# A change to a kernel

A Trainium2 kernel in raw Bass. Each change is traced through the code before it is run; then its result is given, and at the end why.

## The inputs

From the reference program:

~~~python
kernel_name = 'mk_perceiver_d2_seqx_r2_98d705'
~~~

The reference program's inputs, by name, type and shape:

~~~text
x: float32 [4, 128, 512]
ctx_1024: float32 [4, 2048, 512]
mask_1x1xSxS2_bk0: bool [1, 1, 128, 2048]
L0_xattn_Wq: float32 [512, 512]
L0_xattn_bq: float32 [512]
L0_xattn_Wk: float32 [512, 512]
L0_xattn_bk: float32 [512]
L0_xattn_Wv: float32 [512, 512]
L0_xattn_bv: float32 [512]
L0_xattn_Wo: float32 [512, 512]
L0_xattn_bo: float32 [512]
L0_attn_w_attn: float32 [512, 2056]
L0_attn_w_proj: float32 [1024, 512]
L0_attn_ln_w: float32 [64]
L0_ffn_rw1: float32 [512, 2048]
L0_ffn_rb1: float32 [2048]
L0_ffn_rw2: float32 [2048, 8]
L0_ffn_rb2: float32 [8]
L0_ffn_w1: float32 [8, 512, 2048]
L0_ffn_b1: float32 [8, 2048]
L0_ffn_w2: float32 [8, 2048, 512]
L0_ffn_b2: float32 [8, 512]
L1_xattn_Wq: float32 [512, 512]
L1_xattn_bq: float32 [512]
L1_xattn_Wk: float32 [512, 512]
L1_xattn_bk: float32 [512]
L1_xattn_Wv: float32 [512, 512]
L1_xattn_bv: float32 [512]
L1_xattn_Wo: float32 [512, 512]
L1_xattn_bo: float32 [512]
L1_xattn_gamma: float32 [512]
L1_xattn_beta: float32 [512]
L1_attn_ln_w: float32 [512]
L1_attn_ln_b: float32 [512]
L1_attn_tmk: float32 [512]
L1_attn_tmv: float32 [512]
L1_attn_tmr: float32 [512]
L1_attn_decay_w: float32 [512]
L1_attn_Wk: float32 [512, 512]
L1_attn_Wv: float32 [512, 512]
L1_attn_Wr: float32 [512, 512]
L1_attn_Wo: float32 [512, 512]
L1_ffn_router_w: float32 [512, 8]
L1_ffn_router_b: float32 [8]
L1_ffn_we_gate: float32 [8, 512, 512]
L1_ffn_we_up: float32 [8, 512, 512]
L1_ffn_we_down: float32 [8, 512, 512]
~~~

## The kernel

This version passes the check below. Parts that the changes do not touch are left out, as marked.

~~~python
from contextlib import ExitStack
import numpy as np
import concourse.bass as bass
from concourse import mybir
from concourse.alu_op_type import AluOpType as ALU
ACT = mybir.ActivationFunctionType
AX = mybir.AxisListType
F32 = mybir.dt.float32
F32R = mybir.dt.float32r
U8 = mybir.dt.uint8
U32 = mybir.dt.uint32
P = 128
D = 512
C = D // P
NB = 4
TOK = NB * P
KEYS = 2048
HEADS = 16
HD = D // HEADS
# ... lines 20 to 23 left out
NE = 8
HID = 2048
LN_EPS = 1e-5
NEG = -1e9
class Mem:
# ... lines 29 to 32 left out
    def sb(self, name, shape, dt=F32):
        return self.ctx.enter_context(self.nc.sbuf_tensor(f"{self.stage}_{name}", shape, dt))
# ... lines 35 to 42 left out
    def __init__(self, engine, sem, turn=0, per_turn=0):
        self.engine, self.sem, self.base, self.n = engine, sem, turn * per_turn, 0
# ... lines 45 to 52 left out
def f32(ap):
    return ap.bitcast(F32)
# ... lines 55 to 76 left out
def finish_rows(nc, dve, k, squared, n, twice=False):
# ... lines 78 to 107 left out
def stage_cross(nc, k, name, t, L, x, x_in, mask, norm, prefetch):
# ... lines 109 to 116 left out
    LAG = 2
# ... lines 118 to 121 left out
    with ExitStack() as ctx:
# ... lines 123 to 132 left out
        part, acc = m.sb("part", [P, 2, D]), m.sb("acc", [P, 2, D])
# ... lines 134 to 146 left out
        xn, xT, wqT = pr[:, 0], pr[:, 1], pt
# ... lines 148 to 154 left out
        var_done, std_done, xn_done, x_turned, xT_done = (sem(s) for s in ("var", "std", "xn_done", "x_turned", "xT_done"))
# ... lines 156 to 163 left out
        ps = k["ps"]
        S, TB, OB, KV = ps[0:4], ps[4:6], ps[6], ps[7]
# ... lines 166 to 174 left out
        if norm:
            gamma_row, beta_row = spare[:, 2, :], spare[:, 3, :]
            y = (spare[:, 0, :], spare[:, 1, :], spare[:, 3, :], pr[:, 0, 0, :])
            yvar, ystd, summed, squared = (sem(s) for s in ("yvar", "ystd", "summed", "squared"))
        with nc.Block() as block:
# ... lines 180 to 264 left out
            def _(pe):
# ... lines 266 to 280 left out
                def project_v(g, n):
# ... lines 282 to 288 left out
                    to = TB[at] if at < LAG else KV
# ... lines 290 to 309 left out
                def scores(u):
# ... lines 311 to 316 left out
                    for i, (q_part, k_part) in enumerate(((qhi, khi), (qhi, klo), (qlo, khi))):
                        for h in range(HPT):
                            rows = slice(h * HD, (h + 1) * HD)
# ... lines 320 to 425 left out
            def _(dve):
# ... lines 427 to 495 left out
                def keep_output(u):
# ... lines 497 to 503 left out
                    to = acc[:, b % 2, :] if i == 0 else part[:, i % 2, :]
# ... lines 505 to 516 left out
                def fold_max(g):
# ... lines 518 to 521 left out
                    new, here = low_run[:, i % 2, :], nmax[:, b % 2, i, :]
# ... lines 523 to 626 left out
            def _(act):
# ... lines 628 to 674 left out
                def keep_turned(u, n):
                    act.wait_ge(p_turned, T4 * u + n + 1)
                    after(act, pv_made, u)
                    nc.scalar.copy(pt[:, n, :], TB[1][:]).then_inc(pt_act, 1)
                def keep_output(u):
                    act.wait_ge(pv_made, u + 1)
                    nc.scalar.copy(oT[:, u % 2, :], OB[:, 0:P]).then_inc(oT_done, 1)
# ... lines 682 to 751 left out
def stage_retention(nc, k, t, x, x_out, slots, prefetch):
# ... lines 753 to 756 left out
    with ExitStack() as ctx:
# ... lines 758 to 766 left out
        xn = m.sb("xn", [P, NB, D])
        xT = m.sb("xT", [P, NB, C, P])
# ... lines 769 to 787 left out
        S = {}
# ... lines 789 to 794 left out
        ps, ps2 = k["ps"], k["ps2"]
# ... lines 796 to 799 left out
        with nc.Block() as block:
            @block.sync
            def _(sp):
# ... lines 803 to 817 left out
                if x_out is not None:
                    for b in range(NB):
                        sp.wait_ge(S["res"], b + 1)
                        sp.dma_start(x_out[b], x[:, b, :]).then_inc(S["stored"], 16)
                    sp.wait_ge(S["stored"], 16 * NB)
# ... lines 823 to 834 left out
            def _(pe):
                def turn_x(b):
                    pe.wait_ge(S["xn"], b + 1)
# ... lines 838 to 840 left out
                def project(b):
                    pe.wait_ge(S["xT"], b + 1)
# ... lines 843 to 881 left out
                def scores(b):
                    pe.wait_ge(S["qk_copied"], 3 * b + 3)
                    after(pe, S["num_read"], 4 * b)
                    pe.wait_ge(S["xT"], NB)
# ... lines 886 to 896 left out
                def numerators(b):
                    for i in range(4):
                        pe.wait_ge(S["squared"], 4 * b + (i + 1 if b == NB - 1 else 4))
# ... lines 900 to 948 left out
            def _(act):
                def keep_xT(b):
                    act.wait_ge(S["xturned"], b + 1)
                    nc.scalar.copy(xT[:, b].rearrange("p c t -> p (c t)"), ps[b][:]).then_inc(S["xT"], 1)
# ... lines 953 to 970 left out
                def keep_qk(b):
                    for i in range(3):
                        act.wait_ge(S["qk_turned"], 3 * b + i + 1)
                        dst = (qT if i < 2 else kT)[:, (i % 2) * 4:(i % 2 + 1) * 4, :].rearrange("p h t -> p (h t)")
                        nc.scalar.copy(dst, ps[4 + i % 2][:]).then_inc(S["qk_copied"], 1)
# ... lines 976 to 985 left out
                def squares(b):
                    act.wait_ge(S["r_ready"], b + 1)
                    nc.scalar.square(s_abs[:], u[:]).then_inc(S["squared"], 4)
                def keep_a_part(b, i):
                    act.wait_ge(S["a_turned"], 4 * b + i + 1)
                    nc.scalar.copy(aT[:, i * 4:(i + 1) * 4, :].rearrange("p h t -> p (h t)"), ps[4 + i % 2][:]).then_inc(S["a_copied"], 1)
# ... lines 992 to 994 left out
                def last_squares():
                    act.wait_ge(S["r_ready"], NB)
                    for i in range(4):
                        for h in range(4 * i, 4 * i + 4):
                            last = nc.scalar.activation(s_abs[:, h, :], u[:, h, :], ACT.Square, scale=ru[:, h:h + 1])
                        last.then_inc(S["squared"], 1)
# ... lines 1001 to 1011 left out
                def keep_y_half(b, i):
                    act.wait_ge(S["y_turned"], 2 * b + i + 1)
                    nc.scalar.copy(yT[:, i * 4:(i + 1) * 4, :].rearrange("p c t -> p (c t)"), ps[4 + i][:]).then_inc(S["y_copied"], 1)
# ... lines 1015 to 1063 left out
            def _(dve):
                s = Steps(dve, S["lstep"])
                def normalise(b):
                    nc.vector.tensor_scalar(xn[:, b, :], x[:, b, :], mv[:, b, 0:1], rstd[:, b:b + 1],
                                            ALU.subtract, ALU.mult).then_inc(S["xn"], 1)
# ... lines 1069 to 1147 left out
                def standardise(b, at, n):
# ... lines 1149 to 1159 left out
                    for i, four, num in groups:
                        nc.vector.tensor_tensor(yc[:, four, :], num[:, :, 0:RD],
                                                col[:, 2, four].unsqueeze(2).to_broadcast([P, 4, RD]), ALU.subtract).then_inc(S["num_read"], 1)
# ... lines 1163 to 1213 left out
def stage_experts(nc, k, name, t, x, x_out, xg, od, layer, prefetch):
    HT = HID // P if layer == 0 else C
    GR = HT // C
    MORE = (2 * TOK - 1) // P
# ... lines 1218 to 1220 left out
    first = layer == 0
    LATE = 2
    EARLY = NT - LATE
    names = ("L0_ffn_w1", "L0_ffn_w2") if first else ("L1_ffn_we_gate", "L1_ffn_we_up", "L1_ffn_we_down")
    KINDS = len(names)
# ... lines 1226 to 1231 left out
    else:
        stream = [(0, 0), (1, 0)]
        for g in range(1, NG):
            stream += [(0, g), (1, g), (2, g - 1)]
# ... lines 1236 to 1241 stand in the diff
        rows_in = big[:, 0:(NT - 1) * D].rearrange("p (i d) -> p i d", i=NT - 1)
        back = rows_in[:, 0:2 * NB, :]
        own = 3 if first else RW
# ... lines 1245 to 1247 left out
        whi = [m.sb(f"whi{i}", [P, 2, C * D], F32R) for i in range(KINDS)]
        wlo = [m.sb(f"wlo{i}", [P, 2, C * D], F32R) for i in range(KINDS)]
        xn, xT = m.sb("xn", [P, NB, D]), m.sb("xT", [P, C, TOK])
        xThi, xTlo = m.sb("xThi", [P, 2, C * P], F32R), m.sb("xTlo", [P, 2, C * P], F32R)
        hc, act_h = xT[:, 0:2, :], xT[:, 2:4, :]
        hhi, hlo = m.sb("hhi", [P, 2, C * P], F32R), m.sb("hlo", [P, 2, C * P], F32R)
        def xT_hi(c):
            return (xThi if c < 2 else xTlo)[:, c % 2, :]
        def xT_lo(c):
            return (hhi if c < 2 else hlo)[:, c % 2, :]
# ... lines 1258 to 1260 left out
        if first:
            rw1 = big[:].rearrange("p (g c h) -> p g c h", g=GR, c=C)
            rb1, hr = m.sb("rb1", [P, HT]), m.sb("hr", [P, HT, TOK])
# ... lines 1264 to 1266 left out
            b1, b1_more = m.sb("b1", [P, NE * HT]), m.sb("b1_more", [P, MORE, HT])
            b2, weT = m.sb("b2", [NE, D]), xn[0:NE, 3, :]
            we2, we = m.sb("we2", [P, NB, 2, NE]), m.sb("we", [P, NB, NE])
        else:
            raw = own_places
        RT = HT if first else C
# ... lines 1273 to 1281 stand in the diff
        kept_f, back_f, back_i = m.sb("kept_f", [P, NB, 2]), m.sb("back_f", [P, NB, 2]), m.sb("back_i", [P, NB * 2], U32)
        kept_prob = m.sb("kept_prob", [P, NB, 2])
        low_slot, low_next, low_prob = (m.sb(n, [P, NB, 2]) for n in ("low_slot", "low_next", "low_prob"))
# ... lines 1285 to 1290 left out
        before = m.sb("before", [P, P])
# ... lines 1292 to 1295 left out
        slot, slot2, slot3 = m.sb("slot", [P, NB, NE]), m.sb("slot2", [P, NB, NE]), m.sb("slot3", [P, NB, NE])
        slot_of, slot_f, slot_i = m.sb("slot_of", [P, NB, 2, NE]), m.sb("slot_f", [P, NB, 2]), m.sb("slot_i", [P, NB * 2], U32)
        owner, owner_f, owner_i = m.sb("owner", [P, MORE, NE]), m.sb("owner_f", [P, MORE]), m.sb("owner_i", [P, MORE], U32)
# ... lines 1299 to 1305 stand in the diff
        hi_done, lo_done = [m.sem(f"hi{i}") for i in range(KINDS)], [m.sem(f"lo{i}") for i in range(KINDS)]
        x_turned, xhi_done, xlo_done = m.sem("x_turned"), m.sem("xhi"), m.sem("xlo")
        hid_made, up_made, kept, h_turned, silu_done = (m.sem(n) for n in ("hid", "up", "kept", "h_turned", "silu"))
        hhi_done, hlo_done, out_made, out_kept = (m.sem(n) for n in ("hhi", "hlo", "out_made", "out_kept"))
# ... lines 1310 to 1313 left out
        ps = k["ps"]
        HB, TB, OB, XB = ps[0:2], ps[2:4], ps[4:6], ps[6]
# ... lines 1316 to 1318 left out
        with nc.Block() as block:
            @block.sync
            def _(sp):
# ... lines 1322 to 1331 left out
                if first:
# ... lines 1333 to 1344 left out
                    sp.wait_ge(s_["logits_made"], 1)
# ... lines 1346 to 1355 left out
                def load_owners():
                    sp.wait_ge(s_["owners"], 1)
                    for i in range(MORE):
                        owners[NE + i] = sp.value_load(owner_i[0:1, i:i + 1], min_val=0, max_val=NE - 1)
                        if first:
                            sp.dma_start(b1_more[:, i, :], t["L0_ffn_b1"][:, bass.ds(owners[NE + i] * HT, HT)]).then_inc(s_["b1_more"], 16)
                sp.wait_ge(s_["scattered"], 16 * 2 * NB)
                load_rows(0)
                for n in range(ahead, len(stream)):
                    if n == ahead + 3:
                        load_rows(1)
                    if n == ahead + 9:
                        sp.wait_ge(s_["late_turned"], LATE)
# ... lines 1369 to 1379 left out
                if x_out is not None:
                    for b in range(NB):
                        sp.wait_ge(s_["out"], b + 1)
                        sp.dma_start(x_out[b], x[:, b, :]).then_inc(s_["stored"], 16)
                    sp.wait_ge(s_["stored"], 16 * NB)
            @block.gpsimd
            def _(pool):
# ... lines 1387 to 1391 left out
                for to, pattern, base in ((number[:], [[1, NE]], 0), (first_slot[:], [[P, NE]], 0),
                                          (more_slot[:], [[-P, NE]], (NE - 1) * P), (full[:], [[0, NE], [P, 3]], P),
                                          (tile_no[:], [[1, MORE], [0, NE]], 0), (in_tile[:], [[1, P]], 0),
                                          (in_late[:], [[P, LATE], [1, P]], EARLY * P)):
                    nc.gpsimd.iota(to, pattern=pattern, base=base, channel_multiplier=0,
                                   allow_small_or_imprecise_dtypes=True).then_inc(s_["cut"], 1)
# ... lines 1398 to 1403 stand in the diff
                                                 in_=xn[:, i // 2, :], in_offset=None).then_inc(s_["scattered"], 16)
                pool.wait_ge(s_["probs"], 1)
# ... lines 1406 to 1412 left out
            def _(pe):
                for b in range(NB):
                    pe.wait_ge(s_["xn"], b + 1)
                    for c in range(C):
                        last = pe.transpose(ps[c][:, b * P:(b + 1) * P], xn[:, b, c * P:(c + 1) * P], k["ident"][:])
                        if b == NB - 1:
                            last.then_inc(s_["turned"], 1)
                def hidden(j):
# ... lines 1421 to 1424 left out
                    for c in range(C):
                        at = c * D + q * P
                        if j == 0:
                            pe.wait_ge(s_["xT"], c + 1)
                        last = three_products(pe, ps[4 + j % 2][:], whi[1][:, g % 2, at:at + P], wlo[1][:, g % 2, at:at + P],
                                              xT_hi(c), xT_lo(c), c == 0, c == C - 1)
                    last.then_inc(s_["h_made"], 1)
                def to_logits(rows, g, n):
# ... lines 1433 to 1440 stand in the diff
                if first:
                    for j in range(HT):
# ... lines 1443 to 1448 left out
                else:
                    pe.wait_ge(s_["wide"], 1)
# ... lines 1451 to 1457 stand in the diff
                pe.wait_ge(s_["cut"], 9)
                pe.wait_ge(s_["taken"], 1)
                pe.matmul(ps[6][:, 0:NB * NE], before[:], taken[:].rearrange("p b e -> p (b e)"), start=True, stop=False)
# ... lines 1461 to 1480 stand in the diff
                    pe.wait_ge(s_["late_kept"], LATE)
                    for b in range(NB):
                        last = pe.transpose(ps[7][0:NE, b * P:(b + 1) * P], we[:, b, :], k["ident"][:])
                    last.then_inc(s_["we_turned"], 1)
                def turn_late(l):
                    pe.wait_ge(s_["late_made"], l + 1)
                    for b in range(NB):
                        last = pe.transpose(LB[l][:, b * P:(b + 1) * P], late_of[:, l, b * P:(b + 1) * P], k["ident"][:])
                    last.then_inc(s_["late_turned"], 1)
                def join_late(l):
                    pe.wait_ge(out_kept, EARLY + l + 1)
                    if l == 0:
                        pe.wait_ge(s_["late_kept"], LATE)
                        pe.wait_ge(xlo_done, NT)
                        if first:
                            pe.wait_ge(s_["b_in"], 32)
                            pe.wait_ge(s_["weT"], 1)
                    for b in range(NB):
                        if first and l == 0:
                            pe.matmul(JB[b][:], weT[:, b * P:(b + 1) * P], b2[:], start=True, stop=False)
                        last = pe.matmul(JB[b][:], late_T[:, l, b * P:(b + 1) * P], ob[:, (EARLY + l) % 2, :],
                                         start=(l == 0 and not first), stop=(l == LATE - 1))
                        if l == LATE - 1:
                            last.then_inc(s_["y_made"], 1)
                def turn_x(i):
# ... lines 1506 to 1508 left out
                    after(pe, xlo_done, i)
                    for c in range(C):
                        last = pe.transpose(XB[:, c * P:(c + 1) * P], rows_in[:, i - 1, c * P:(c + 1) * P], k["ident"][:])
                    last.then_inc(x_turned, 1)
# ... lines 1513 to 1518 stand in the diff
                                              whi[kind][:, g % 2, c * D:(c + 1) * D], wlo[kind][:, g % 2, c * D:(c + 1) * D],
                                              c == 0, c == C - 1)
                    return last
                def turn_h(g):
# ... lines 1523 to 1527 left out
                    to = TB[g % 2] if first else TB[0]
                    for r in range(C):
                        last = pe.transpose(to[:, r * P:(r + 1) * P], hc[:, g % 2, r * P:(r + 1) * P], k["ident"][:])
                    last.then_inc(h_turned, 1)
                def contract(g):
                    i, j = g // GR, g % GR
                    pe.wait_ge(lo_done[KINDS - 1], g + 1)
                    pe.wait_ge(hlo_done, g + 1)
                    if j == 0:
                        after(pe, out_kept, i - 1)
                        if i == 1:
                            pe.wait_ge(s_["late_kept"], LATE)
                    for r in range(C):
                        last = three_products(pe, OB[i % 2][:], hhi[:, g % 2, r * P:(r + 1) * P], hlo[:, g % 2, r * P:(r + 1) * P],
                                              whi[KINDS - 1][:, g % 2, r * D:(r + 1) * D], wlo[KINDS - 1][:, g % 2, r * D:(r + 1) * D],
                                              j == 0 and r == 0, j == GR - 1 and r == C - 1)
# ... lines 1544 to 1555 stand in the diff
                            turn_x(g // GR + 1)
                        if g == NG + 1:
                            join_late(0)
# ... lines 1559 to 1562 left out
                else:
                    for g in range(NG + 1):
# ... lines 1565 to 1574 left out
                        if g == 0:
                            place_next()
                            for l in range(LATE):
# ... lines 1578 to 1584 left out
            def _(act):
                def high(kind, g):
                    n = place[kind, g]
# ... lines 1588 to 1590 left out
                    nc.scalar.copy(whi[kind][:, g % 2, :], raw[n % RW]).then_inc(hi_done[kind], 1)
                def high_x(i):
                    act.wait_ge(x_turned, i + 1)
                    if first:
                        after(act, hid_made, GR * (i - 1))
                    else:
                        after(act, up_made, i - 1)
                    nc.scalar.copy(xThi[:, i % 2, :], XB[:]).then_inc(xhi_done, 1)
                def keep_late(l):
                    act.wait_ge(s_["late_turned"], l + 1)
                    act.wait_ge(s_["scattered"], 16 * 2 * NB)
                    act.wait_ge(x_turned, 1 if first else 2)
                    nc.scalar.copy(late_T[:, l, :], LB[l][:]).then_inc(s_["late_kept"], 1)
                def store(i):
# ... lines 1605 to 1610 stand in the diff
                    else:
                        act.wait_ge(r1_in[g], 16)
                    after(act, s_["h_made"], C * (g - 1))
                    nc.scalar.copy(whi[1][:, g % 2, :].rearrange("p (c h) -> p c h", c=C), router[g]).then_inc(rhi_done, 1)
                if first:
                    high_router(0)
                    for c in range(C):
                        act.wait_ge(s_["turned"], c + 1)
                        nc.scalar.copy(xT_hi(c), ps[c][:]).then_inc(s_["xThi"], 1)
                    high_router(1)
                    act.wait_ge(s_["rw_in"], RWN)
                    for j in range(HT):
                        act.wait_ge(s_["h_made"], j + 1)
                        nc.scalar.activation(hr[:, j, :], ps[4 + j % 2][:], ACT.Silu, bias=rb1[:, j:j + 1]) \
                            .then_inc(s_["h_read"], 1)
                        if j in (C - 1, 2 * C - 1):
# ... lines 1627 to 1634 stand in the diff
                nc.scalar.activation(e2[:], gap[:], ACT.Exp).then_inc(s_["e2"], 1)
                def near_next():
                    act.wait_ge(s_["low_slots"], 1)
                    for i, to in enumerate((next_1st, next_2nd)):
                        for b in range(NB):
                            nc.scalar.activation(to[:, b * P:(b + 1) * P], in_tile[:], ACT.Abs, bias=low_next[:, b, i:i + 1]).then_inc(s_["apart"], 1)
                    act.wait_ge(s_["apart"], 2 * NB)
                    for to in (next_1st, next_2nd):
                        nc.scalar.activation(to, to, ACT.Relu, bias=k["ones"][:, 0:1], scale=-1.0).then_inc(s_["near"], 1)
                def late_distances():
                    act.wait_ge(s_["low_slots"], 1)
                    for b in range(NB):
                        for i, to in enumerate((late_of, late_2nd)):
                            nc.scalar.activation(to[:, :, b * P:(b + 1) * P], in_late[:], ACT.Abs, bias=low_slot[:, b, i:i + 1]) \
                                .then_inc(s_["late_apart"], 1)
                def late_shares():
                    act.wait_ge(s_["late_apart"], 2 * NB)
                    act.wait_ge(s_["low_prob"], 1)
                    for b in range(NB):
                        for i, to in enumerate((late_of, late_2nd)):
                            nc.scalar.activation(to[:, :, b * P:(b + 1) * P], to[:, :, b * P:(b + 1) * P], ACT.Relu,
# ... lines 1656 to 1663 stand in the diff
                    high_x(0)
                    late_shares()
                if first:
                    act.wait_ge(s_["b_in"], 32)
                    for g in range(NG + 2):
                        if g < NG:
                            act.wait_ge(hid_made, g + 1)
                            after(act, h_turned, g - 1)
                            nc.scalar.copy(hc[:, g % 2, :], HB[g % 2][:]).then_inc(kept, 1)
                        if 1 <= g <= NG:
# ... lines 1674 to 1676 left out
                            if j == NE * GR:
                                act.wait_ge(s_["b1_more"], 16 * MORE)
                            i, q = j // GR, (j % GR) * C
                            for r in range(C):
                                bias = b1[:, i * HT + q + r:i * HT + q + r + 1] if i < NE else \
                                    b1_more[:, i - NE, q + r:q + r + 1]
# ... lines 1683 to 1700 left out
                else:
                    for g in range(NG + 1):
# ... lines 1703 to 1706 left out
                        if g >= 1:
                            act.wait_ge(h_turned, g)
                            after(act, out_made, g - 2)
                            nc.scalar.copy(hhi[:, (g - 1) % 2, :], TB[0][:]).then_inc(hhi_done, 1)
# ... lines 1711 to 1720 left out
                        if g >= 1:
                            act.wait_ge(out_made, g)
                            after(act, od_done[(g - 1) % 2], 16 * ((g - 1) // 2))
                            nc.scalar.copy(ob[:, (g - 1) % 2, :], OB[(g - 1) % 2][:]).then_inc(out_kept, 1)
                        if 1 <= g <= EARLY:
                            store(g - 1)
                        if g == 1:
                            for l in range(LATE):
                                keep_late(l)
            @block.vector
            def _(dve):
# ... lines 1732 to 1734 left out
                for b in range(NB):
                    nc.vector.tensor_scalar(xn[:, b, :], x[:, b, :], mv[:, b, 0:1], rstd[:, b:b + 1],
                                            ALU.subtract, ALU.mult).then_inc(s_["xn"], 1)
                def low_router(g):
                    dve.wait_ge(rhi_done, g + 1)
                    nc.vector.tensor_tensor(wlo[1][:, g % 2, :].rearrange("p (c h) -> p c h", c=C), router[g],
                                            f32(whi[1][:, g % 2, :]).rearrange("p (c h) -> p c h", c=C), ALU.subtract) \
                        .then_inc(rlo_done, 1)
                if first:
                    low_router(0)
                for c in range(C):
# ... lines 1746 to 1752 stand in the diff
                    n = place[kind, g]
                    dve.wait_ge(hi_done[kind], g + 1)
                    nc.vector.tensor_tensor(wlo[kind][:, g % 2, :], raw[n % RW], f32(whi[kind][:, g % 2, :]), ALU.subtract).then_inc(lo_done[kind], 1)
# ... lines 1756 to 1759 left out
                    low(0, 1)
                    low_router(3)
                nc.vector.tensor_reduce(fold[:], k["ident"][:].rearrange("p (g e) -> p e g", g=C)[:, 0:NE, :], AX.X, ALU.add) \
# ... lines 1763 to 1769 stand in the diff
                for b in range(NB):
                    s.mark(nc.vector.max(best[:, b, :], logit[:, b, :]))
                s.wait()
                for b in range(NB):
                    s.mark(nc.vector.max_index(bidx[:, b, :], best[:, b, :], logit[:, b, :]))
                nc.vector.tensor_tensor(gap[:], best[:, :, 1], best[:, :, 0], ALU.subtract).then_inc(s_["gap"], 1)
# ... lines 1776 to 1793 left out
                s.then(nc.vector.tensor_tensor(extra_at[:], extra_end[:], extra[:], ALU.subtract))
# ... lines 1795 to 1801 left out
                s.then(nc.vector.tensor_reduce(slot_f[:], slot_of[:], AX.X, ALU.add))
                nc.vector.tensor_copy(slot_i[:], slot_f[:].rearrange("p b k -> p (b k)")).then_inc(s_["slots"], 1)
                if not first:
                    s.mark(nc.vector.tensor_scalar(low_next[:], slot_f[:], -1.0, float(P), ALU.mult, ALU.add))
                nc.vector.tensor_scalar(low_slot[:], slot_f[:], -1.0, None, ALU.mult).then_inc(s_["low_slots"], 1)
                for two in ((0, 1), (2, 3)):
                    for b in two:
# ... lines 1809 to 1815 stand in the diff
                nc.vector.tensor_scalar(owner_i[:], owner_f[:], float(NE - 1), None, ALU.min).then_inc(s_["owners"], 1)
                dve.wait_ge(s_["e2"], 1)
# ... lines 1818 to 1820 left out
                def weigh_pairs():
                    if first:
                        s.then(nc.vector.tensor_tensor(we2[:], chosen[:], prob[:].unsqueeze(3).to_broadcast([P, NB, 2, NE]), ALU.mult))
                        nc.vector.tensor_tensor(we[:], we2[:, :, 0, :], we2[:, :, 1, :], ALU.add).then_inc(s_["we"], 1)
                    s.then(nc.vector.tensor_scalar(kept_f[:], slot_f[:], float(EARLY * P), None, ALU.is_lt))
                    s.mark(nc.vector.tensor_tensor(kept_prob[:], kept_f[:], prob[:], ALU.mult))
                    s.then(nc.vector.tensor_tensor(back_f[:], kept_f[:], slot_f[:], ALU.mult))
                    nc.vector.tensor_copy(back_i[:], back_f[:].rearrange("p b k -> p (b k)")).then_inc(s_["probs"], 1)
                def keep_weights():
                    if first:
                        dve.wait_ge(s_["we_turned"], 1)
                        dve.wait_ge(s_["scattered"], 16 * 2 * NB)
# ... lines 1833 to 1840 stand in the diff
                    after(dve, od_done[i % 2], 16 * (i // 2))
                    nc.vector.tensor_copy(ob[:, i % 2, :], OB[i % 2][:]).then_inc(out_kept, 1)
# ... lines 1843 to 1847 left out
                def add_late():
                    dve.wait_ge(s_["late_near"], 2 * NB)
                    for l in range(LATE):
                        nc.vector.tensor_tensor(late_of[:, l, :], late_of[:, l, :], late_2nd[:, l, :], ALU.add).then_inc(s_["late_made"], 1)
# ... lines 1852 to 1864 stand in the diff
                    add_late()
                if first:
                    for g in range(NG + 2):
                        if g == GR + 1:
                            keep_weights()
                        if g % GR == 2 and g // GR + 1 < NT:
                            low_x(g // GR + 1)
                        if 1 <= g <= NG:
# ... lines 1873 to 1877 left out
                            nc.vector.tensor_tensor(hlo[:, j % 2, :], act_h[:, j % 2, :], f32(hhi[:, j % 2, :]), ALU.subtract) \
# ... lines 1879 to 1908 left out
                for b in range(NB):
                    if not first:
                        add_back(b)
                    dve.wait_ge(s_["y_made"], b + 1)
# ... lines 1913 to 1918 left out
def stage_rwkv(nc, k, t, x, x_out):
    KINDS = 3
    with ExitStack() as ctx:
# ... lines 1922 to 1930 left out
        whi, wlo = ([m.sb(f"{n}{i}", [P, C, D], F32R) for i in range(KINDS + 1)] for n in ("whi", "wlo"))
# ... lines 1932 to 1941 left out
        s_ = {n: m.sem(n) for n in ("c_in", "dstep", "std", "zn", "turned", "zT", "decay", "rise", "blend", "hi", "lo",
                                    "whi", "wlo", "v_made", "vT", "k_made", "kv", "state", "shi", "slo", "r_made", "r", "o_made",
                                    "rate", "done", "stored", "grown", "xz")}
        w_in = [m.sem(f"w_in{i}") for i in range(KINDS + 1)]
        ps = k["ps"]
        with nc.Block() as block:
            @block.sync
            def _(sp):
# ... lines 1950 to 1953 left out
                for i in (2, 3):
                    sp.wait_ge(s_["wlo"], i - 1)
                    sp.dma_start(raw[i % 2], weights[i]).then_inc(w_in[i], 16)
                if x_out is not None:
                    sp.wait_ge(s_["done"], NB)
                    sp.dma_start(x_out.rearrange("b p d -> p b d"), x[:]).then_inc(s_["stored"], 16)
                    sp.wait_ge(s_["stored"], 16)
# ... lines 1961 to 1967 left out
            def _(pe):
                def flat(tile, c):
                    return tile[:, c].rearrange("p b t -> p (b t)")
                for b in range(NB):
                    pe.wait_ge(s_["zn"], b + 1)
                    for c in range(C):
                        last = pe.transpose(ps[c][:, b * P:(b + 1) * P], zn[:, b, c * P:(c + 1) * P], k["ident"][:])
                        if b == NB - 1:
                            last.then_inc(s_["turned"], 1)
                for i, (made, banks) in enumerate((("v_made", ps[4:8]), ("k_made", ps[0:4]))):
                    pe.wait_ge(s_["wlo"], i + 1)
# ... lines 1979 to 1985 left out
                pe.wait_ge(s_["wlo"], 3)
# ... lines 1987 to 1993 left out
                pe.wait_ge(s_["wlo"], 4)
# ... lines 1995 to 2001 left out
            def _(act):
                def high_weights(i):
# ... lines 2004 to 2007 left out
                    nc.scalar.copy(whi[i][:], raw[i % 2]).then_inc(s_["whi"], 1)
                def high(i, c):
                    act.wait_ge(s_["blend"], C * i + c + 1)
                    nc.scalar.copy(hi[i][:, c], blend[:, c % 2]).then_inc(s_["hi"], 1)
# ... lines 2012 to 2016 left out
                for c in range(C):
                    act.wait_ge(s_["turned"], c + 1)
# ... lines 2019 to 2026 left out
                for o in range(C):
                    act.wait_ge(s_["v_made"], o + 1)
                    nc.scalar.copy(vT[:, o, :], ps[4 + o][:]).then_inc(s_["vT"], 1)
# ... lines 2030 to 2036 left out
                for b in range(NB):
                    act.wait_ge(s_["state"], C * (b + 1))
                    nc.scalar.copy(shi[:, :, b, :], state[:, :, b, :]).then_inc(s_["shi"], 1)
# ... lines 2040 to 2043 left out
            def _(dve):
                s = Steps(dve, s_["dstep"])
                def low_weights(i):
                    dve.wait_ge(s_["whi"], i + 1)
                    nc.vector.tensor_tensor(wlo[i][:], raw[i % 2], f32(whi[i][:]), ALU.subtract).then_inc(s_["wlo"], 1)
# ... lines 2049 to 2053 left out
                def low(i, c):
                    dve.wait_ge(s_["hi"], C * i + c + 1)
                    nc.vector.tensor_tensor(lo[i][:, c], blend[:, c % 2], f32(hi[i][:, c]), ALU.subtract).then_inc(s_["lo"], 1)
                dve.wait_ge(s_["std"], 1)
                s.then(nc.vector.reciprocal(rstd[:], std[:]))
                for b in range(NB):
                    nc.vector.tensor_scalar(zn[:, b, :], x[:, b, :], mv[:, b, 0:1], rstd[:, 1, b:b + 1],
                                            ALU.subtract, ALU.mult).then_inc(s_["zn"], 1)
# ... lines 2062 to 2066 left out
                def climb(c):
                    dve.wait_ge(s_["zT"], c + 1)
                    nc.vector.tensor_tensor(rise[:, c], zT[:, c, :, 1:P + 1], zT[:, c, :, 0:P], ALU.subtract).then_inc(s_["rise"], 1)
# ... lines 2070 to 2102 left out
def build(nc, t, out, stages=99):
# ... lines 2104 to 2107 left out
    with ExitStack() as ctx:
        k = {
            "ident": ctx.enter_context(nc.sbuf_tensor("ident", [P, P], F32)),
            "ones": ctx.enter_context(nc.sbuf_tensor("ones", [P, P], F32)),
            "stats": ctx.enter_context(nc.sbuf_tensor("row_stats", [P, NB, 6], F32)),
            "mv": ctx.enter_context(nc.sbuf_tensor("row_mv", [P, NB, 2], F32)),
            "ve": ctx.enter_context(nc.sbuf_tensor("row_ve", [P, 2, NB], F32)),
            "low_mean": ctx.enter_context(nc.sbuf_tensor("low_mean", [P, NB], F32)),
            "row_var": ctx.enter_context(nc.sbuf_tensor("row_var", [P, NB], F32)),
            "land": [ctx.enter_context(nc.sbuf_tensor(f"land{i}", [P, C * D], F32)) for i in range(2)],
# ... lines 2118 to 2120 left out
            "root": ctx.enter_context(nc.sbuf_tensor("root", [P, 1], F32)),
# ... lines 2122 to 2127 left out
        rows = ctx.enter_context(nc.sbuf_tensor("rows", [P, NB, D], F32))
# ... lines 2129 to 2198 left out
~~~

## The check

Each version is built for the chip and then run in the instruction-level simulator with its race detector on. The run must end, and the outputs must be finite and agree with the reference within bounds. A version can fail by a data race, a semaphore race, a deadlock, NaN or inf, wrong values, a read of memory that it has not written, or a refusal by the build. The simulator fills memory that was never written with NaN and refuses most reads of bytes that still belong to an earlier tile.

## Change 1, to the kernel above

~~~diff
--- before.py
+++ after.py
@@ -1236,6 +1236,7 @@
         stream += [(2, NG - 1)]
         ahead = 5
     place = {block: n for n, block in enumerate(stream)}
+    ps_of = k["ps"]
     with ExitStack() as ctx:
         m = Mem(nc, ctx, name, k["spent"])
         big = m.sb("big", [P, C * HID] if first else [P, (NT - 1) * D])
@@ -1273,9 +1274,11 @@
         rw2, rw2_wide = m.sb("rw2", [P, RT, NE]), ob[:, 1, 0:RT * HD].rearrange("p (j e) -> p j e", j=RT)
         rb2, fold = m.sb("rb2", [P, NE]), m.sb("fold", [P, NE])
         part = ob[:, 0, :]
-        here = xT[:, 3, :].rearrange("p (b t) -> p b t", b=NB)
+        here = hlo[:, 0, :].rearrange("p (b t) -> p b t", b=NB)
+        xn_hi, xn_lo = (tile[KINDS - 1][:, 1, :].rearrange("p (b d) -> p b d", b=NB) for tile in (whi, wlo))
+        XLO = (ps_of[4], ps_of[5])
         next_1st, next_2nd = rows_in[:, 6, :], rows_in[:, 7, :]
-        here_next = xT[:, 1, :].rearrange("p (b t) -> p b t", b=NB)
+        here_next = hlo[:, 1, :].rearrange("p (b t) -> p b t", b=NB)
         late_of, late_2nd = rows_in[:, 9:9 + LATE, :], rows_in[:, 9 + LATE:9 + 2 * LATE, :]
         late_T = xn[:, 0:LATE, :]
         in_tile, in_late = m.sb("in_tile", [P, P]), m.sb("in_late", [P, LATE, P])
@@ -1299,7 +1302,7 @@
         raw_in = [m.sem(f"raw{i}") for i in range(RW)]
         s_ = {n: m.sem(n) for n in ("rw_in", "b_in", "wide", "folds", "xThi", "here", "late_made", "probs", "late_turned", "late_kept", "dstep", "std", "xn", "turned", "xT", "h_made", "h_read", "logits_made",
                                     "logits_kept", "logits", "gap", "e2", "filled", "cut", "taken", "seen", "ranked", "slots", "owners", "scattered",
-                                    "we", "we_turned", "weT", "y_made", "y_added", "b1_more", "out", "stored", "summed", "squared", "low_slots", "apart", "near", "next", "late_apart", "low_prob", "late_near")}
+                                    "we", "we_turned", "weT", "y_made", "y_added", "b1_more", "out", "stored", "summed", "squared", "low_slots", "apart", "near", "next", "late_apart", "low_prob", "late_near", "xn_hi", "xn_lo", "xT_late")}
         xg_in = [m.sem(f"xg{i}") for i in range(4)]
         r1_in = [m.sem(f"r1_in{i}") for i in range(GR)]
         rhi_done, rlo_done = m.sem("rhi"), m.sem("rlo")
@@ -1398,6 +1401,11 @@
                 pool.wait_ge(s_["filled"], 1)
                 pool.wait_ge(s_["rw_in"], RWN)
                 nc.gpsimd.tensor_copy(rw2_wide[:, :, 0:NE], rw2[:]).then_inc(s_["wide"], 1)
+                if first:
+                    pool.wait_ge(s_["h_made"], HT)
+                for b in range(NB):
+                    pool.wait_ge(s_["xn_hi"], b + 1)
+                    nc.gpsimd.tensor_tensor(xn_lo[:, b, :], xn[:, b, :], f32(xn_hi[:, b, :]), ALU.subtract).then_inc(s_["xn_lo"], 1)
                 pool.wait_ge(s_["slots"], 1)
                 for i in range(2 * NB):
                     nc.gpsimd.indirect_dma_start(out=xg, out_offset=bass.IndirectOffsetOnAxis(ap=slot_i[:, i:i + 1], axis=0),
@@ -1433,8 +1441,10 @@
                     if first:
                         pe.wait_ge(s_["h_read"], C * (g + 1))
                     for q in range(C):
-                        if not first:
+                        if not first and q < 2:
                             pe.wait_ge(s_["xT"], q + 1)
+                        elif not first:
+                            pe.wait_ge(s_["xT_late"], q - 1)
                         last = pe.matmul(ps[6][q * HD:(q + 1) * HD, :], rw2_wide[:, C * g + q, :], rows[:, C * g + q, :],
                                          start=(g == 0), stop=(g == n - 1))
                     return last
@@ -1451,7 +1461,7 @@
                     last = to_logits(xT, 0, 1)
                 last.then_inc(s_["logits_made"], 1)
                 pe.wait_ge(s_["folds"], 1)
-                pe.wait_ge(s_["logits_kept"], 1)
+                pe.wait_ge(s_["logits_kept"], 1 if first else 2)
                 for b in range(NB):
                     last = pe.matmul(ps[7][:, b * NE:(b + 1) * NE], part[:, b * P:(b + 1) * P], fold[:], start=True, stop=True)
                 last.then_inc(s_["logits"], 1)
@@ -1461,20 +1471,23 @@
                 pe.wait_ge(s_["seen"], 2)
                 pe.matmul(ps[6][:, 0:NB * NE], k["ones"][:], seen[:, 0:NB, :].rearrange("p b e -> p (b e)"), start=False, stop=True)
                 pe.matmul(ps[5][:, 0:NE], k["ones"][:], seen[:, NB, :], start=True, stop=True).then_inc(s_["ranked"], 1)
+                def place(i, taker, b):
+                    for to, rows in ((XB, xn_hi), (XLO[i], xn_lo)):
+                        for c in range(C):
+                            last = pe.matmul(to[:, c * P:(c + 1) * P], rows[:, b, c * P:(c + 1) * P], taker[:, b, :],
+                                             start=(b == 0 and c == 0), stop=(b == NB - 1), skip_group_check=True)
+                    return last
                 def place_first():
                     for b in range(NB):
                         pe.wait_ge(s_["here"], b + 1)
-                        for c in range(C):
-                            last = pe.matmul(XB[:, c * P:(c + 1) * P], xn[:, b, c * P:(c + 1) * P], here[:, b, :],
-                                             start=(b == 0 and c == 0), stop=(b == NB - 1), skip_group_check=True)
+                        pe.wait_ge(s_["xn_lo"], b + 1)
+                        last = place(0, here, b)
                     last.then_inc(x_turned, 1)
                 def place_next():
-                    pe.wait_ge(xlo_done, 1)
+                    pe.wait_ge(xhi_done, 1)
                     pe.wait_ge(s_["next"], 1)
                     for b in range(NB):
-                        for c in range(C):
-                            last = pe.matmul(XB[:, c * P:(c + 1) * P], xn[:, b, c * P:(c + 1) * P], here_next[:, b, :],
-                                             start=(b == 0 and c == 0), stop=(b == NB - 1), skip_group_check=True)
+                        last = place(1, here_next, b)
                     last.then_inc(x_turned, 1)
                 def turn_weights():
                     pe.wait_ge(s_["we"], 1)
@@ -1513,6 +1526,7 @@
                 def expand(bank, kind, g):
                     i = g // GR
                     pe.wait_ge(lo_done[kind], g + 1)
+                    pe.wait_ge(xhi_done, i + 1)
                     pe.wait_ge(xlo_done, i + 1)
                     for c in range(C):
                         last = three_products(pe, bank[:], xThi[:, i % 2, c * P:(c + 1) * P], xTlo[:, i % 2, c * P:(c + 1) * P],
@@ -1544,12 +1558,13 @@
                     last.then_inc(out_made, 1)
                 place_first()
                 if first:
-                    for l in range(LATE):
-                        turn_late(l)
                     for g in range(NG + 2):
                         if g < NG:
                             after(pe, kept, g - 1)
                             expand(HB[g % 2], 0, g).then_inc(hid_made, 1)
+                        if g == 0:
+                            for l in range(LATE):
+                                turn_late(l)
                         if 1 <= g <= NG:
                             turn_h(g - 1)
                         if g % GR == 2 and g // GR + 1 < NT:
@@ -1605,6 +1620,10 @@
                     act.wait_ge(out_kept, i + 1)
                     act.dma_start(od[i * P:(i + 1) * P, :], ob[:, i % 2, :]).then_inc(od_done[i % 2], 16)
                 nc.scalar.sqrt(std[:], ve[:]).then_inc(s_["std"], 1)
+                def high_rows():
+                    for b in range(NB):
+                        act.wait_ge(s_["xn"], b + 1)
+                        nc.scalar.copy(xn_hi[:, b, :], xn[:, b, :]).then_inc(s_["xn_hi"], 1)
                 def high_router(g):
                     if g < 2:
                         act.wait_ge(k["landed"][g], 16 * landings[g])
@@ -1627,8 +1646,15 @@
                             high_router(j // C + 2)
                         if j in (2, C + 2):
                             high(0, j // C)
+                    high_rows()
                     high(1, 0)
                 else:
+                    high_rows()
+                    for c in (2, 3):
+                        act.wait_ge(s_["turned"], c + 1)
+                        nc.scalar.copy(xT[:, c, :], ps[c][:]).then_inc(s_["xT_late"], 1)
+                    act.wait_ge(s_["logits_made"], 1)
+                    nc.scalar.copy(part[:, 2 * P:], ps[6][:, 2 * P:]).then_inc(s_["logits_kept"], 1)
                     high(0, 0)
                     high(1, 0)
                 act.wait_ge(s_["gap"], 1)
@@ -1656,8 +1682,8 @@
                                                  bias=prob[:, b, i:i + 1], scale=low_prob[:, b, i:i + 1]).then_inc(s_["late_near"], 1)
                 if first:
                     late_distances()
+                    high_x(0)
                     late_shares()
-                    high_x(0)
                 else:
                     near_next()
                     late_distances()
@@ -1746,7 +1772,7 @@
                     if first:
                         dve.wait_ge(s_["xThi"], c + 1)
                         nc.vector.tensor_tensor(xT_lo(c), ps[c][:], f32(xT_hi(c)), ALU.subtract).then_inc(s_["xT"], 1)
-                    else:
+                    elif c < 2:
                         dve.wait_ge(s_["turned"], c + 1)
                         nc.vector.tensor_copy(xT[:, c, :], ps[c][:]).then_inc(s_["xT"], 1)
                 def low(kind, g):
@@ -1763,7 +1789,10 @@
                     .then_inc(s_["folds"], 1)
                 dve.wait_ge(s_["rw_in"], RWN)
                 dve.wait_ge(s_["logits_made"], 1)
-                nc.vector.tensor_copy(part, ps[6][:]).then_inc(s_["logits_kept"], 1)
+                if first:
+                    nc.vector.tensor_copy(part, ps[6][:]).then_inc(s_["logits_kept"], 1)
+                else:
+                    nc.vector.tensor_copy(part[:, 0:2 * P], ps[6][:, 0:2 * P]).then_inc(s_["logits_kept"], 1)
                 dve.wait_ge(s_["logits"], 1)
                 s.then(nc.vector.tensor_tensor(logit[:], ps[7][:, 0:NB * NE].rearrange("p (b e) -> p b e", b=NB),
                                                rb2[:].unsqueeze(1).to_broadcast([P, NB, NE]), ALU.add))
@@ -1809,7 +1838,7 @@
                         s.mark(nc.vector.tensor_scalar(here[:, b, :], in_tile[:], slot_f[:, b, 0:1], None, ALU.is_equal))
                     s.wait()
                     for b in two:
-                        nc.vector.scalar_tensor_tensor(out=here[:, b, :], in0=in_tile[:], scalar=slot_f[:, b, 1:2], in1=here[:, b, :],
+                        nc.vector.scalar_tensor_tensor(out=here[:, b, :], in0=in_tile[:], scalar=slot_f[:, b, 1:2], in1=f32(here[:, b, :]),
                                                        op0=ALU.is_equal, op1=ALU.add).then_inc(s_["here"], 1)
                 s.then(nc.vector.tensor_tensor(owner[:], extra_end[:].unsqueeze(1).to_broadcast([P, MORE, NE]), tile_no[:], ALU.is_le))
                 s.then(nc.vector.tensor_reduce(owner_f[:], owner[:], AX.X, ALU.add))
@@ -1833,8 +1862,12 @@
                         dve.wait_ge(x_turned, 1)
                         nc.vector.tensor_copy(weT, ps[7][0:NE, :]).then_inc(s_["weT"], 1)
                 def low_x(i):
-                    dve.wait_ge(xhi_done, i + 1)
-                    last = nc.vector.tensor_tensor(xTlo[:, i % 2, :], XB[:], f32(xThi[:, i % 2, :]), ALU.subtract)
+                    if i < (1 if first else 2):
+                        dve.wait_ge(x_turned, i + 1)
+                        last = nc.vector.tensor_copy(xTlo[:, i % 2, :], XLO[i][:])
+                    else:
+                        dve.wait_ge(xhi_done, i + 1)
+                        last = nc.vector.tensor_tensor(xTlo[:, i % 2, :], XB[:], f32(xThi[:, i % 2, :]), ALU.subtract)
                     last.then_inc(xlo_done, 1)
                 def keep_out(i):
                     dve.wait_ge(out_made, GR * (i + 1))
@@ -1852,13 +1885,13 @@
                 nc.vector.tensor_scalar(low_prob[:], prob[:], -1.0, None, ALU.mult).then_inc(s_["low_prob"], 1)
                 if first:
                     weigh_pairs()
+                    low_x(0)
                     add_late()
-                    low_x(0)
                     low(1, 0)
                 else:
                     low(0, 0)
                     dve.wait_ge(s_["near"], 2)
-                    nc.vector.tensor_tensor(xT[:, 1, :], next_1st, next_2nd, ALU.add).then_inc(s_["next"], 1)
+                    nc.vector.tensor_tensor(hlo[:, 1, :], next_1st, next_2nd, ALU.add).then_inc(s_["next"], 1)
                     low_x(0)
                     low(1, 0)
                     weigh_pairs()
~~~

### Trace

1. The hunks, in the diff's order.
 - `ps_of = k["ps"]` is a new name.
 - `here`/`here_next` move from `xT[:, 3]`/`xT[:, 1]` to `hlo[:, 0]`/`hlo[:, 1]`. `xn_hi`/`xn_lo` are slot 1 of `whi`/`wlo[KINDS - 1]`. `XLO` is banks 4 and 5.
 - Semaphores `xn_hi`, `xn_lo` and `xT_late` are added.
 - Pool gains four subtracts into `xn_lo`.
 - `to_logits` waits on `xT` for q 0 and 1, and on `xT_late` for q 2 and 3.
 - `logits_kept` needs 2 in layer 1.
 - `place` writes XB and `XLO[i]`. `place_next` waits on `xhi_done`.
 - `expand` also waits on `xhi_done`. `turn_late` moves behind `expand(0)` in layer 0.
 - ACT gains `high_rows`, two xT copies and half of the `part` copy, and `high_x(0)` moves.
 - DVE drops xT copies 2 and 3, halves the `part` copy, takes `in1` as f32, changes `low_x`, and moves the `next` write and `low_x(0)`.

2. Name shadowing: `def place` sits inside `def _(pe)`. ACT and DVE use `place[kind, g]` in their own functions and still see the dict. The printed PE lines never index `place`. This closes.

3. Shapes and dtypes. `whi[i]` is `[P, 2, C*D]`, so slot 1 holds 2048 elements, equal to NB·D = 4·512. `hlo` slots hold 512, equal to NB·P. Both matmul operands are F32R. `here` holds 0 and 1, so XB receives hi and XLO receives lo. The subtract on Pool has only SBUF operands, so the no-PSUM rule for GpSimd is kept.

4. Does `xn_hi` in layer 0 overwrite router weights? Router g = 3 uses `whi[1][:, 1]`. `high_rows` follows the ACT loop whose last trip waits `h_made >= 16`, after the last `hidden`. Pool waits `h_made` HT before `wlo[1][:, 1]`. The DVE read in `low_router(3)` feeds those same products. All of these are ordered.

5. Does `here` overwrite `xT_lo(2)`, which is also `hlo[:, 0]`? DVE writes `here` after `logits`, which follows every `hidden`. The later `hlo` slot 0 writer depends on `expand(0)`, which PE issues after `place_first`. Slot 1 in layer 1 is rewritten for g = 1, after `expand` for i = 1, which PE reaches after `place_next`. Both slots are safe.

6. xn: ACT and Pool read it; `xn_lo` 1..4 are awaited before `place_first` raises `x_turned`. `keep_late` and `keep_weights` wait for `x_turned`, so `late_T` and `weT` come afterwards. The loop positions of later `high(KINDS - 1, 1)` calls are left out and are not guessed.

7. Layer 1 xT copies: `turned` 1 and 2 release DVE on banks 0 and 1; `turned` 3 and 4 release ACT on banks 2 and 3. q = 2 waits `xT_late >= 1` and q = 3 waits `>= 2`. ACT's later `logits_made` wait comes after both increments, so there is no cycle. The banks differ, so there is no collision here.

8. The `part` split in layer 1. PE does `last.then_inc(s_["logits_made"], 1)` once. ACT: `act.wait_ge(s_["logits_made"], 1)`, then `nc.scalar.copy(part[:, 2 * P:], ps[6][:, 2 * P:])`. DVE: `dve.wait_ge(s_["logits_made"], 1)`, then `tensor_copy(part[:, 0:2 * P], ps[6][:, 0:2 * P])`. SBUF columns are 256..511 and 0..255, disjoint. The count is 1 + 1 = 2 and PE waits for 2, so that wait is exact. Does anything order the two PSUM reads? They name the same 2 KiB bank 6 on all 128 partitions, both are released by the same value, and neither waits for the other. The Trainium skill's PSUM page states that a ScalarE read and a VectorE read of one bank and quadrant collide even at disjoint columns. Layer 0 keeps one DVE copy and has no such pair. This is an unordered bank access, found.

9. Bank 4 as `XLO[0]`. The layer 0 router used `ps[4 + j % 2]`, all read by ACT before logits. The next writer is `contract(0)`, behind `hlo_done`, which depends on `expand(0)`, which waits `xlo_done >= 1`, after `low_x(0)` has read bank 4. This closes.

10. Bank 5 as `XLO[1]`. `ranked` data is consumed before the slots that `next` derives from. `contract(1)` waits `hlo_done >= 2`, behind `xlo_done >= 2`. The loop at g = 0 in layer 1 has `place_next()` followed by `for l in range(LATE)`. If that body is `turn_late(l)`, it writes `LB[l]` after waiting only for `late_made`. LB's definition is left out, but `contract` waits `late_kept` exactly when `i == 1`, which suggests one LB bank is `OB[1]` = bank 5. Then the lo sums could be overwritten before `low_x(1)` reads them. With the lines hidden, this stays a second suspicion that points to an unordered PSUM access too.

11. XB reuse. `place_next` waits `xhi_done >= 1`, and `low_x(0)` no longer reads XB, so that is sufficient. `low_x(0)` reads bank 4 while `high_x(0)` reads bank 6, which are different banks. In layer 0 `turn_x(1)` comes after `expand(0)`, which waited `xhi_done >= 1`, so ACT's read is complete.

12. Deadlock in layer 0: `high_x(0)` before `late_shares` needs only `x_turned` 1, which needs `here`, `xn_lo` and `xn_hi`. DVE issues `here` long before `low_prob` and `low_x(0)`. `turn_late` behind `expand(0)` needs `lo_done[0]`, `xhi_done` and `xlo_done`, and all precede `add_late`. No cycle appears.

13. Weighing: dtype, count and lifetime checks close on the printed lines. The ACT and DVE reads of bank 6 are released together by one semaphore value with nothing between them, and step 10 adds a likely overwrite of bank 5. Both are of the same class, so a race report is forecast. The remaining doubt is whether the detector reports two reads and what LB is.

Verdict before the run: it fails with a data race (chance of passing: 22 in 100).

### Result

The version failed with a data race.

~~~text
PsumBankConflict: PSUM bank conflict (core 0): Activation READ(bank6) and the earlier DVE READ(bank6) both use PSUM bank 6, partitions 0-31, and nothing orders them: the earlier instruction is DVE instruction #2219 and engine Activation is only synchronized with DVE instructions through #2217.
Prior Instruction I-26255 : DVE TensorCopy wait:S[moe1_logits_made]>=1 out=[dt.float32@moe1_ob_set:[[1024, 128], [1, 256]]] in=[dt.float32@bank6_set:[[512, 128], [1, 256]]]  update:S[moe1_logits_kept]++1
Current Instruction I-25870 : ACT TensorCopy wait:S[moe1_logits_made]>=1 out=[dt.float32@moe1_ob_set+256:[[1024, 128], [1, 256]]] in=[dt.float32@bank6_set+256:[[512, 128], [1, 256]]]  update:S[moe1_logits_kept]++1
~~~

## Trying a fix

Step 8 found it: DVE instruction #2219 and the Activation copy both read bank6 after `moe1_logits_made` reaches 1, and Activation knows DVE only through #2217. A wait for DVE's `logits_kept` orders them. Step 10's likely bank 5 overwrite needs `xlo_done` 2 before `turn_late`.

~~~diff
--- before.py
+++ after.py
@@ -1590,4 +1590,5 @@
                         if g == 0:
                             place_next()
+                            pe.wait_ge(xlo_done, 2)
                             for l in range(LATE):
                                 turn_late(l)
@@ -1655,4 +1656,5 @@
                         nc.scalar.copy(xT[:, c, :], ps[c][:]).then_inc(s_["xT_late"], 1)
                     act.wait_ge(s_["logits_made"], 1)
+                    act.wait_ge(s_["logits_kept"], 1)
                     nc.scalar.copy(part[:, 2 * P:], ps[6][:, 2 * P:]).then_inc(s_["logits_kept"], 1)
                     high(0, 0)
~~~

The first `logits_kept` increment can only be DVE's, since ACT's own follows its wait; PE still counts 2. DVE's copy needs nothing that ACT does later. The `xlo_done` wait lets `low_x(1)` empty bank 5 first; that call needs `x_turned` 2, already raised by `place_next`. Its left-out position on DVE is the main deadlock risk, though `expand` for i = 1 needs the same count. Other left-out lines could hide a second fault. Chance of passing: 77 in 100.

The patched version passed the check.

The pass confirms that ACT's wait orders the bank 6 reads, though the patched version was not run on a chip. That wait cures the fault and gives up any overlap of the two half copies. "needs `xlo_done` 2 before `turn_late`" rests on the left-out definition of `LB`; the fix's diff prints `turn_late(l)` in that loop. The reported pair comes before `place_next`, so the message does not show whether the `xlo_done` wait is needed.

## Why change 1 failed

The Trainium skill's page on PSUM gives the rule: two engines may not use one bank and 32-partition quadrant at once, two reads included, even at disjoint columns. Before the change, one DVE copy read the whole bank in both layers, so there was no second reader to order. A chip could meet this fault too: the page reports a `PSUM_COLLISION` error and mostly wrong data for colliding readers.

The trace in hindsight. The forecast of the trace was right, and step 8 decided it. Its count holds: 1 + 1 = 2 for PE, a wait that orders PE after both copies but not the copies against each other. Step 13 calls the other finding "a likely overwrite of bank 5". No run bears that out: step 10 rested on the left-out definition of `LB` and the left-out body of the `g == 0` loop, and no message names bank 5. The patched version's pass does not prove it either, since that version has both waits. Step 13 also says too much in that the lifetime checks close on the printed lines: step 6 left the positions of the later `high(KINDS - 1, 1)` calls open. The failing run settles the doubt whether the detector reports two reads: it does.

To carry over. When two engines use PSUM, as in a copy split between ScalarE and VectorE, check that a wait orders the two accesses or that they use different banks or quadrants. Disjoint columns of one bank are not enough.
